# A change to a kernel

A Trainium2 kernel in raw Bass. Each change is traced through the code before it is run; then its result is given, and at the end why.

## The inputs

From the reference program:

~~~python
kernel_name = 'mk_audio_tower_d1_tok_audfeat512_r4_2a58a2'
~~~

The reference program's inputs, by name, type and shape:

~~~text
x: float32 [128, 750, 32]
L0_tok_W: float32 [512, 128]
L0_tok_b: float32 [128]
L0_attn_Wq: float32 [8, 128, 64]
L0_attn_Wk: float32 [8, 128, 64]
L0_attn_Wv: float32 [8, 128, 128]
L0_attn_Wlt: float32 [1024, 128]
L0_ffn_Wr: float32 [128, 8]
L0_ffn_br: float32 [8]
L0_ffn_W1: float32 [8, 128, 512]
L0_ffn_b1: float32 [8, 512]
L0_ffn_W2: float32 [8, 512, 128]
L0_ffn_b2: float32 [8, 128]
~~~

## The kernel

This version passes the check below. Parts that the changes do not touch are left out, as marked.

~~~python
from contextlib import ExitStack
import concourse.bass as bass
from concourse import mybir
ALU = mybir.AluOpType
ACT = mybir.ActivationFunctionType
F32 = mybir.dt.float32
F32R = mybir.dt.float32r
I32 = mybir.dt.int32
AX_X = mybir.AxisListType.X
P = 128
B, L, FEAT = 128, 750, 32
PATCH, STRIDE = 16, 8
S = (L - PATCH) // STRIDE + 1
D = 128
H, E = 8, 64
NE, FF = 8, 512
FC = FF // P
EPS = 1e-5
T = B * S
ROW = STRIDE * FEAT
NROW = S + 1
KC = ROW // P
GB = 4
NG = B // GB
GT = GB * S
HH = H // 2
UN = 2 * GB
# ... lines 28 to 30 left out
RT = CT // P
NT = T // P
TURNS = 4
LAG_P = 2
AC = H * D // P
# ... lines 36 to 39 left out
TILES = 2 * T // TT + NE - 1
# ... lines 41 to 47 left out
XRING = 4
WB = FC * 2 * D
SETUP = 11
assert 2 * T % TT == 0 and T % CT == 0 and GT <= 512 and HH * S == GT and H * S * D == S * H * D
def at_least(eng, sem, value):
    if isinstance(value, int) and value <= 0:
        return
    eng.wait_ge(sem, value)
def back(g, k, lag):
    k -= lag
    while k < 0:
        g, k = g - 1, k + UN
    return g, k
def exists(g):
    return not isinstance(g, int) or 0 <= g < NG
def build(nc, x, tok_w, tok_b, wq, wk, wv, wlt, wr, br, w1, b1, w2, b2, out):
    ax_dram = nc.dram_tensor("ax_scratch", (T * H * D,), F32, kind="Internal").ap()
# ... lines 65 to 67 left out
    ax_in = ax_dram.rearrange("(b f h i) -> b f h i", f=D, h=H, i=S)
    ax_rows = ax_dram.rearrange("(t c) -> t c", c=H * D)
    x_rows = x.rearrange("b l f -> b (l f)")
    with ExitStack() as ctx, nc.allow_non_contiguous_dma("biases once"):
        def sb(name, shape, dt=F32, stack=ctx):
            return stack.enter_context(nc.sbuf_tensor(name, shape, dt))
        def sem(name):
            return ctx.enter_context(nc.semaphore(name))
        ident = sb("ident", [P, P])
        center = sb("center", [P, P])
        average = sb("average", [P, 1])
        ones = sb("ones", [P, P])
        before = sb("before", [P, P])
# ... lines 81 to 95 left out
        power = sb("power", [P, GB])
        rank = sb("rank", [P, RT, NE])
        arow0 = sb("arow0", [P, RT, H * D])
        raw = arow0[:].rearrange("p r n -> p (r n)")
        hch0 = sb("hch0", [D, CT])
        first = ExitStack()
        tokw = sb("tokw", [P, 2 * KC, D], stack=first)
        tokb = sb("tokb", [D, 1], stack=first)
        pair_h = sb("pair_h", [D, H, D], F32R, stack=first)
        pair_l = sb("pair_l", [D, H, D], F32R, stack=first)
        wv_h = sb("wv_h", [D, H, D], F32R, stack=first)
        wv_l = sb("wv_l", [D, H, D], F32R, stack=first)
        w1last_b = sb("w1last_b", [P, NE // 2 * FF], stack=first)
# ... lines 109 to 119 stand in the diff
        xtok_h = sb("xtok_h", [S, 2, GB, D], F32R, stack=first)
        xtok_l = sb("xtok_l", [S, 2, GB, D], F32R, stack=first)
        z = sb("z", [D, 2, GB, H, S], stack=first)
        peak = sb("peak", [S, 2, HH], stack=first)
        cent = sb("cent", [S, 2, HH, S], stack=first)
        expo = sb("expo", [S, 2, HH, S], stack=first)
        total = sb("total", [S, 2, HH], stack=first)
        inv = sb("inv", [S, 2, HH], stack=first)
        prob = sb("prob", [S, 2, HH, S], stack=first)
        probT_h = sb("probT_h", [S, 2, HH, S], F32R, stack=first)
        probT_l = sb("probT_l", [S, 2, HH, S], F32R, stack=first)
        mix_room = w2s[:].rearrange("p e n -> p (e n)")
        mix_h, mix_l = (mix_room[:, j * H * GT:(j + 1) * H * GT].rearrange("d (h b i) -> d h b i", h=H, b=GB)
                        for j in (0, 1))
        val = sb("val", [D, 2, GB, HH, S], stack=first)
        w1last_a = w2room[:].rearrange("p e n -> p (e n)")[:, 2 * H * GT:2 * H * GT + NE // 2 * FF]
        w1last = (w1last_a, w1last_b[:])
        wv_raw = val[:].rearrange("d a b h i -> d (a b h i)")[:, 0:H * D].rearrange("d (h f) -> d h f", h=H)
        first.close()
# ... lines 139 to 143 left out
        arow = [arow0, sb("arow1", [P, RT, H * D], stack=second)]
# ... lines 145 to 195 left out
        bank = [ctx.enter_context(nc.psum_tensor(f"bank{i}", [P, 512], F32)) for i in range(8)]
        front_ps, score_ps, probT_ps, mix_ps, val_ps = bank[0:2], bank[2:4], bank[4:6], bank[6], bank[7]
        turn_ps, proj_ps, tok_ps, res_ps = (bank[0], bank[1], bank[4], bank[7]), bank[2], bank[3], bank[3]
        count_ps, logit_ps = bank[5], bank[6]
        lg_ps = logit_ps[:, 0:RT * (NE + 1)].rearrange("p (r e) -> p r e", r=RT)
        cum_ps, ntile_ps, row_ps = res_ps[:, 0:NE], res_ps[:, 64:64 + NE], bank[6][0:1, 0:2 * TILES]
        xt_ps, hid_ps, y_ps, yt_ps = bank[0], bank[1:5], bank[5:7], bank[7]
        ws_small, ws_tok, ws_qk, ws_v, ws_lt, ws_1, ws_2 = (sem(n) for n in (
            "ws_small", "ws_tok", "ws_qk", "ws_v", "ws_lt", "ws_1", "ws_2"))
        cs = sem("cs")
        qkT_done, qkT_kept, pair_done, pair_kept = (sem(n) for n in ("qkT_done", "qkT_kept", "pair_done", "pair_kept"))
        split_v, split_lt, high_kept, low_kept, split_c = (sem(n) for n in (
            "split_v", "split_lt", "high_kept", "low_kept", "split_c"))
# ... lines 209 to 216 stand in the diff
        score_done, peak_kept, cent_kept, exp_kept, total_kept, inv_kept = (sem(n) for n in (
            "score_done", "peak_kept", "cent_kept", "exp_kept", "total_kept", "inv_kept"))
        prob_kept, probT_done, probTh_kept, probTl_kept = (sem(n) for n in (
            "prob_kept", "probT_done", "probTh_kept", "probTl_kept"))
        mix_done, mixh_kept, mixl_kept, val_done, val_kept = (sem(n) for n in (
            "mix_done", "mixh_kept", "mixl_kept", "val_done", "val_kept"))
        val_out = [sem("val_out0"), sem("val_out1")]
        a_in = [sem("a_in0"), sem("a_in1")]
        aT_done, aTh_kept, aTl_kept, proj_done, h1_kept = (sem(n) for n in (
            "aT_done", "aTh_kept", "aTl_kept", "proj_done", "h1_kept"))
        wrc_done, wrc_kept, lean_kept, square_kept, var2_kept, rstd2_kept, shift_kept = (sem(n) for n in (
            "wrc_done", "wrc_kept", "lean_kept", "square_kept", "var2_kept", "rstd2_kept", "shift_kept"))
        lg_done, route, mask_kept, gap_kept, gapexp_kept, count_done, posi_kept = (sem(n) for n in (
            "lg_done", "route", "mask_kept", "gap_kept", "gapexp_kept", "count_done", "posi_kept"))
        trow_kept, res_done, res_kept, goal_kept = (sem(n) for n in (
            "trow_kept", "res_done", "res_kept", "goal_kept"))
        scattered = [sem("scattered0"), sem("scattered1")]
        passed, counted, entries_kept, listed = (sem(n) for n in ("passed", "counted", "entries_kept", "listed"))
        padi_kept, holds_kept = sem("padi_kept"), sem("holds_kept")
        table, pads_in, spares_in = (sem(n) for n in ("table", "pads_in", "spares_in"))
        tile_in = [sem(f"tile_in{i}") for i in range(XRING)]
        w1_in, w2_in = ([sem(f"{n}{i}") for i in (0, 1)] for n in ("w1_in", "w2_in"))
        xt_done, xh_kept, xl_kept = (sem(n) for n in ("xt_done", "xh_kept", "xl_kept"))
        hid_done, hidh_kept, hidl_kept, part_done = (sem(n) for n in ("hid_done", "hidh_kept", "hidl_kept", "part_done"))
        yT_kept, yt_done, ytok_kept = (sem(n) for n in ("yT_kept", "yt_done", "ytok_kept"))
        y_out = [sem("y_out0"), sem("y_out1")]
        y_in = [sem(f"y_in{i}") for i in range(FIN)]
        sum1_kept, sum2_kept = sem("sum1_kept"), sem("sum2_kept")
        out_sent = [sem(f"out_sent{i}") for i in range(FIN)]
# ... lines 246 to 249 left out
        mm = nc.tensor.matmul
        def three(dst, wh, wl, vh, vl, start, stop):
            mm(dst, wh, vh, start=start, stop=False)
            mm(dst, wh, vl, start=False, stop=False)
            return mm(dst, wl, vh, start=False, stop=stop)
        def steps_first(eng, step):
            for g in (0, 1):
                for k in range(UN):
                    step(g, k, 0, g)
            with eng.Fori(1, NG // 2 - 1) as i:
                for q in (0, 1):
                    for k in range(UN):
                        step(2 * i + q, k, i, q)
            for g in (NG - 2, NG - 1):
                for k in range(UN):
# ... lines 265 to 294 left out
        def pool_waits(*waits):
            for sm, v in waits:
                at_least(nc.gpsimd, sm, v)
            nc.gpsimd.sem_inc(passed, 1)
# ... lines 299 to 304 left out
        def first_part_computed(eng):
            eng.wait_ge(h_out, 16 * NG)
            eng.wait_ge(val_kept, H * NG)
# ... lines 308 to 312 left out
        def _(sp):
            def load_x(g, i, q):
                at_least(sp, xT_done, KC * (g - 1))
                if isinstance(g, int):
                    src = x_rows[g * GB:(g + 1) * GB, 0:NROW * ROW]
                else:
                    src = x_rows[bass.ds(g * GB, GB), 0:NROW * ROW]
                sp.dma_start(xin[:, q], src.rearrange("b (r c) -> r b c", c=ROW)).then_inc(x_in[q], 16)
            def store_h(g):
                at_least(sp, h_kept, g + 1)
                dst = h_dram[:, g * GT:(g + 1) * GT] if isinstance(g, int) else h_dram[:, bass.ds(g * GT, GT)]
                sp.dma_start(dst, hT[:]).then_inc(h_out, 16)
# ... lines 325 to 338 left out
            def step(g, k, i, q):
                nxt = g + 1
                if k == 2 and exists(g + 2):
                    load_x(g + 2, i + 1, q)
                if k == 3 and exists(nxt):
                    store_h(nxt)
                if isinstance(g, int) and g == NG - 1 and k == 0:
                    sp.wait_ge(low_kept, NE)
                    for half in (0, 1):
                        sp.wait_ge(val_out[half], 16 * (CT // GT + 1))
                    load_a(0, 0, 0)
                gv, h = back(g, k, LAG_V)
                if h % HH == HH - 1 and exists(gv):
                    half = h // HH
                    at_least(sp, val_kept, H * gv + h + 1)
                    dst = ax_in[gv * GB:(gv + 1) * GB] if isinstance(gv, int) else ax_in[bass.ds(gv * GB, GB)]
# ... lines 355 to 360 left out
            def chunk(c, i, q, more):
# ... lines 362 to 407 left out
            def rows(ap, c, first):
                sl = slice(first + c * CT, first + (c + 1) * CT) if isinstance(c, int) else bass.ds(c * CT + first, CT)
# ... lines 410 to 417 left out
        def _(pool):
            count = [0]
            def const(ins):
                count[0] += 1
                ins.then_inc(cs, 1)
                return count[0]
            const(pool.memset(ident[:], 0.0))
            const(pool.memset(average[:], 1.0 / D))
            const(pool.memset(center[:], -1.0 / D))
            const(pool.memset(power[:], -0.5))
            const(pool.memset(ones[:], 1.0))
            const(pool.memset(before[:], 1.0))
            pool.wait_ge(cs, count[0])
            const(pool.affine_select(out=ident[:], in_=ident[:], compare_op=ALU.not_equal, fill=1.0, base=0,
                                     pattern=[[-1, P]], channel_multiplier=1))
            const(pool.affine_select(out=center[:], in_=center[:], compare_op=ALU.not_equal, fill=1.0 - 1.0 / D,
# ... lines 434 to 439 left out
            def low_w(src, high, low, n):
                pool.wait_ge(high_kept, n + 1)
                nc.gpsimd.tensor_tensor(low, src, high.bitcast(F32), ALU.subtract).then_inc(low_kept, 1)
            def scale_prob(g, k):
                n = UN * g + k
                at_least(pool, inv_kept, n + 1)
                at_least(pool, exp_kept, n + 1)
                at_least(pool, probT_done, n - 1)
                nc.gpsimd.tensor_tensor(prob[:, k % 2], expo[:, k % 2],
# ... lines 449 to 469 stand in the diff
                    pool.dma_start(raw, w1.rearrange("e d f -> d e f")).then_inc(ws_1, 16)
                    for half in (0, 1):
                        pool.dma_start(w1last[half].rearrange("p (e f) -> p e f", e=NE // 2),
                                       w1[NE // 2 * half:NE // 2 * (half + 1), D - 1, :].partition_broadcast(P)
                                       ).then_inc(ws_last, 16)
                    pool.wait_ge(ws_1, 16)
                    pool.dma_start(raw[D - 1:D, :], b1.rearrange("(o e) f -> o (e f)", o=1)).then_inc(ws_b1, 16)
                if isinstance(g, int) and g == 1:
                    if k == 0:
# ... lines 479 to 482 left out
                    nc.gpsimd.tensor_tensor(raw[0:D - 1, at], raw[0:D - 1, at],
                                            w1last[k // (NE // 2)][0:D - 1, base_at:base_at + FF], ALU.subtract).then_inc(w1_based, 1)
# ... lines 485 to 492 left out
            def lay(ins):
                laid[0] += 1
                ins.then_inc(goal_kept, 1)
# ... lines 496 to 520 left out
            def root2(c, q):
                pool_waits((var2_kept, c + 1), (trow_kept, 2 * c - 2), (mask_kept, c - 1))
                nc.gpsimd.tensor_tensor(rstdB[:, q], varB[:], power[:], ALU.pow).then_inc(rstd2_kept, 1)
            def set_goals(c, q):
                pool_waits((scattered[q], 16 * 2 * RT * (c // 2) if isinstance(c, int) else 8 * 2 * RT * (c - q)))
                mine = trow[:, q, :, :, D:D + 1].bitcast(I32)
                nc.gpsimd.tensor_scalar(mine, mine, 2 * CT, None, ALU.add).then_inc(goal_kept, 1)
            def scatter(c, q, first, last):
                if first == 0:
                    pool_waits((goal_kept, LAID + c + 1), (trow_kept, 2 * c + 2), (posi_kept, c + 1))
                for choice, r in [(k // RT, k % RT) for k in range(first, last)]:
# ... lines 532 to 534 left out
            def chunk(c, i, q, more):
# ... lines 536 to 547 left out
            def tile(n, i, q):
                m = n - 1
                if is_tile(m):
                    b = (q - 1) % XRING
                    pool_waits((tile_in[b], 16 * ((m // XRING if isinstance(m, int) else i - int(q == 0)) + 1)),
# ... lines 553 to 558 left out
            def add_second(c, i, q):
                at_least(pool, sum1_kept, c + 1)
                nc.gpsimd.tensor_tensor(osb[:, q], osb[:, q], yin[:, q, 1], ALU.add).then_inc(sum2_kept, 1)
            blocks(pool, NCH, FIN, add_second)
        @block.scalar
        def _(act):
            A = nc.scalar.activation
            act.dma_start(tokb[:], tok_b.rearrange("(d o) -> d o", o=1)).then_inc(ws_small, 16)
            act.dma_start(raw[:, 0:H * E], wq.rearrange("h d e -> d h e")).then_inc(ws_qk, 16)
            act.dma_start(raw[:, H * E:2 * H * E], wk.rearrange("h d e -> d h e")).then_inc(ws_qk, 16)
            act.dma_start(wrs[:], wr).then_inc(ws_small, 16)
            act.dma_start(brs[:], br.partition_broadcast(P)).then_inc(ws_small, 16)
            act.dma_start(raw[:, 2 * H * E:2 * H * E + AC * D], wlt.rearrange("(c p) d -> p c d", p=P)).then_inc(ws_lt, 16)
            act.wait_ge(cs, 9)
            def keep_xT(g, c):
                at_least(act, xT_done, KC * g + c + 1)
                at_least(act, h_done, g)
# ... lines 576 to 600 stand in the diff
                A(z[:, q, :, h, :], front_ps[h % 2][:, 0:GT].rearrange("d (b j) -> d b j", b=GB),
                  ACT.Copy).then_inc(z_kept, 1)
            for c in range(KC):
# ... lines 604 to 613 stand in the diff
                more = exists(g + 1)
                gt, kt = back(g, k, LAG_TK)
                if exists(gt):
                    n = UN * gt + kt
                    at_least(act, probT_done, n + 1)
                    at_least(act, mix_done, n - 1)
                    A(probT_h[:, kt % 2], probT_ps[kt % 2][0:S, 0:GT].rearrange("j (h i) -> j h i", h=HH),
                      ACT.Copy).then_inc(probTh_kept, 1)
                if more:
# ... lines 623 to 629 stand in the diff
                    if exists(g):
                        n = UN * g + k
                        at_least(act, cent_kept, n + 1)
                        at_least(act, prob_kept, n - 1)
                        A(expo[:, k % 2], cent[:, k % 2], ACT.Exp, scale=1.0 / E).then_inc(exp_kept, 1)
                def keep_mix():
                    gm, km = back(g, k, LAG_M)
                    if exists(gm):
                        n = UN * gm + km
                        half, b = km // GB, km % GB
                        at_least(act, mix_done, n + 1)
                        at_least(act, val_done, H * gm + HH * half - HH)
                        A(mix_h[:, half * HH:(half + 1) * HH, b, :],
                          mix_ps[:, 0:GT].rearrange("d (h i) -> d h i", h=HH), ACT.Copy).then_inc(mixh_kept, 1)
                if k == 1:
                    exponentials()
                if more:
# ... lines 647 to 651 left out
                if k != 1:
                    exponentials()
                gv, h = back(g, k, LAG_V)
                if exists(gv):
                    a = H * gv + h
                    half = h // HH
                    at_least(act, val_done, a + 1)
                    if h % HH == 0:
                        at_least(act, val_out[half], 16 * gv)
# ... lines 661 to 673 stand in the diff
            steps_first(act, step)
            first_part_computed(act)
            def keep_aTh(c, j):
                m = AC * c + j
                at_least(act, aT_done, m + 1)
                at_least(act, proj_done, m - TURNS + 1)
                A(aT_h[:, j % TURNS], turn_ps[j % TURNS][:], ACT.Copy).then_inc(aTh_kept, 1)
            def keep_squares(c, q, half):
                at_least(act, lean_kept, c + 1)
                at_least(act, rstd2_kept, c)
                for r in range(RT // 2 * half, RT // 2 * (half + 1)):
                    ins = A(square[:, r], tok_ps[:, r * D:(r + 1) * D], ACT.Square, scale=D ** -0.5, bias=lean[:, r:r + 1],
                            accum_out=varB[:, r:r + 1])
                ins.then_inc(square_kept, 1)
            def keep_trow(c, q, half):
# ... lines 689 to 691 left out
                for r in range(RT // 2 * half, RT // 2 * (half + 1)):
                    ins = A(trow[:, q, :, r, 0:D - 1], tok_ps[:, r * D:(r + 1) * D - 1].unsqueeze(1).to_broadcast([P, 2, D - 1]),
                            ACT.Identity, scale=rstdB[:, q, r:r + 1], bias=shift[:, q, r:r + 1])
                ins.then_inc(trow_kept, 1)
            def keep_res(c, q):
# ... lines 697 to 700 left out
                A(dst, tok_ps[:].rearrange("p (r d) -> p r d", r=RT), ACT.Copy).then_inc(res_kept, 1)
            def keep_gapexp(c):
                at_least(act, gap_kept, c + 1)
                A(top[:, 3], top[:, 2], ACT.Exp).then_inc(gapexp_kept, 1)
            for j in range(AC):
                keep_aTh(0, j)
            def chunk(c, i, q, more):
                for j in range(AC):
                    if more:
# ... lines 710 to 718 left out
                    if isinstance(c, int) and c in (1, 2) and j >= AC - 4:
                        act.wait_ge(ws_2, 16 * NE)
                        e = 4 * c + j - AC
                        A(w2split[:, e, :, 0], w2raw[:, e, :, 1], ACT.Copy).then_inc(high_kept, 1)
            steps_second(act, chunk)
            lay_pads(act, range(1, NE, 2))
            def keep_x(n, q):
                at_least(act, xt_done, n + 1)
                at_least(act, hid_done, FC * (n - 1))
                A(x_h[:, q % 2], xt_ps[:], ACT.Copy).then_inc(xh_kept, 1)
            def keep_hid(n, f):
                at_least(act, hid_done, FC * n + f + 1)
                at_least(act, part_done, FC * (n - 1) + f + 1)
                A(hid_h[:, f], hid_ps[f][:], ACT.Relu).then_inc(hidh_kept, 1)
            def keep_yT(m, b):
                at_least(act, part_done, FC * (m + 1))
                at_least(act, yt_done, m - 1)
                A(yT[:, b % 2], y_ps[b % 2][:], ACT.Identity, bias=b2t[:, b:b + 1]).then_inc(yT_kept, 1)
# ... lines 737 to 758 left out
        def _(dve):
            V = nc.vector
            dve.wait_ge(cs, 9)
            for j in range(4):
                dve.wait_ge(qkT_done, j + 1)
                V.tensor_copy(raw[0:E, 2048 + 512 * j:2048 + 512 * (j + 1)], bank[2 + j][0:E, :]).then_inc(qkT_kept, 1)
            def split_pair(j):
                dve.wait_ge(pair_done, j + 1)
                src = bank[6 + j][:].rearrange("p (h d) -> p h d", h=4)
                V.tensor_copy(pair_h[:, 4 * j:4 * j + 4], src).then_inc(qkT_kept, 1)
# ... lines 769 to 799 stand in the diff
            V.tensor_tensor(wv_l[:], wv_raw, wv_h[:].bitcast(F32), ALU.subtract).then_inc(split_v, 1)
            def split_rest(k):
                if k == 0:
                    dve.wait_ge(ws_small, 3 * 16)
                    V.tensor_copy(ones_r[:], ones[:]).then_inc(split_c, 1)
                    V.tensor_copy(before_r[:], before[:]).then_inc(split_c, 1)
                if k == 1:
                    dve.wait_ge(ws_lt, 16)
                    lt = raw[:, 2 * H * E:2 * H * E + AC * D].rearrange("p (c d) -> p c d", c=AC)
                    V.tensor_copy(wlt_h[:], lt).then_inc(split_lt, 1)
                    dve.wait_ge(split_lt, 1)
# ... lines 811 to 816 stand in the diff
                    V.tensor_reduce(total[:, ks % 2], expo[:, ks % 2], AX_X, ALU.add).then_inc(total_kept, 1)
# ... lines 818 to 825 stand in the diff
                    at_least(dve, prob_kept, n - 1)
                    V.reciprocal(inv[:, ks % 2], total[:, ks % 2]).then_inc(inv_kept, 1)
                if exists(g):
                    n = UN * g + k
                    at_least(dve, peak_kept, n + 1)
                    at_least(dve, exp_kept, n - 1)
                    V.tensor_tensor(cent[:, k % 2], sc, peak[:, k % 2].unsqueeze(2).to_broadcast([S, HH, S]),
# ... lines 833 to 848 stand in the diff
                    half, b = km // GB, km % GB
                    at_least(dve, mixh_kept, n + 1)
                    V.tensor_tensor(mix_l[:, half * HH:(half + 1) * HH, b, :],
# ... lines 852 to 860 stand in the diff
            first_part_computed(dve)
            def keep_aTl(c, j):
                at_least(dve, aTh_kept, AC * c + j + 1)
                at_least(dve, proj_done, AC * c + j - TURNS + 1)
                V.tensor_tensor(aT_l[:, j % TURNS], turn_ps[j % TURNS][:], aT_h[:, j % TURNS].bitcast(F32),
                                ALU.subtract).then_inc(aTl_kept, 1)
            def keep_h1(c, i, q):
                at_least(dve, proj_done, AC * (c + 1))
                if isinstance(c, int):
# ... lines 870 to 873 left out
                V.tensor_tensor(h1[:, q], proj_ps[:], hch[q][:], ALU.add).then_inc(h1_kept, 1)
            def keep_lean(c):
                at_least(dve, lg_done, c + 1)
                at_least(dve, square_kept, 2 * c)
                V.tensor_copy(lean[:].unsqueeze(2), lg_ps[:, :, NE:NE + 1]).then_inc(lean_kept, 1)
            def keep_var2(c):
                at_least(dve, square_kept, 2 * c + 2)
                at_least(dve, rstd2_kept, c)
                V.tensor_scalar(varB[:], varB[:], EPS, None, ALU.add).then_inc(var2_kept, 1)
            step_no = [0]
            wide = lambda a: a.unsqueeze(2).to_broadcast([P, RT, NE])
            def link(c, ins):
                step_no[0] += 1
                ins.then_inc(route, 1)
                dve.wait_ge(route, NR * c + step_no[0])
            def take_logits(c, q):
# ... lines 890 to 892 left out
                V.scalar_tensor_tensor(shift[:, q], lean[:], D ** 0.5, rstdB[:, q], ALU.mult, ALU.mult).then_inc(shift_kept, 1)
                link(c, V.tensor_tensor(lg[:], lg_ps[:, :, 0:NE], wide(rstdB[:, q]), ALU.mult))
                link(c, V.tensor_tensor(lg[:], lg[:], brs[:].unsqueeze(1).to_broadcast([P, RT, NE]), ALU.add))
# ... lines 896 to 899 left out
            def first_of_equals(c, which):
                kk = top[:, 4 + which]
                link(c, V.tensor_tensor(key[:], eq[:], rank[:], ALU.mult))
                link(c, V.tensor_reduce(kk, key[:], AX_X, ALU.max))
                link(c, V.tensor_tensor(one[:, 1 - which], rank[:], wide(kk), ALU.is_equal))
            def without_first(c):
                link(c, V.scalar_tensor_tensor(lg[:], one[:, 1], -3.0e38, lg[:], ALU.mult, ALU.add))
            def chosen(c):
                at_least(dve, count_done, c)
                V.tensor_tensor(mask[:], one[:, 0], one[:, 1], ALU.add).then_inc(mask_kept, 1)
                V.tensor_tensor(top[:, 2], top[:, 1], top[:, 0], ALU.subtract).then_inc(gap_kept, 1)
            def weigh(c, q):
# ... lines 912 to 915 left out
                ratio = top[:, 3].unsqueeze(2)
                link(c, V.tensor_scalar(top[:, 6], top[:, 3], 1.0, None, ALU.add))
                link(c, V.reciprocal(gate[1], top[:, 6].unsqueeze(2)))
                V.tensor_tensor(gate[0], gate[1], ratio, ALU.mult)
            def rows_of(c, q):
                at_least(dve, count_done, c + 1)
                link(c, V.tensor_tensor(place[:], count_ps[:, 64:64 + RT * NE].rearrange("p (r e) -> p r e", r=RT),
                                        base[:].unsqueeze(1).to_broadcast([P, RT, NE]), ALU.add))
                link(c, V.tensor_tensor(base[:], count_ps[:, 128:128 + NE], base[:], ALU.add))
                link(c, V.tensor_tensor(seat[:], one[:], place[:].unsqueeze(1).to_broadcast([P, 2, RT, NE]), ALU.mult))
                link(c, V.tensor_reduce(posf[:], seat[:], AX_X, ALU.add))
# ... lines 927 to 933 left out
            def chunk(c, i, q, more):
                after_first = not isinstance(c, int) or c > 0
                keep_h1(c, i, q)
                for j in range(AC):
                    if j == 4:
                        keep_var2(c)
                    if more:
# ... lines 941 to 964 left out
            def then(ins):
                done[0] += 1
                ins.then_inc(route, 1)
                dve.wait_ge(route, NR * NCH + done[0])
            V.tensor_copy(padi[:], base[0:1, :]).then_inc(padi_kept, 1)
            then(V.tensor_tensor(held[:], base[:], ebase[:], ALU.subtract))
            V.tensor_scalar(holds[0:MOST], held[0:MOST], starts[0:MOST, 0:1], None, ALU.is_gt).then_inc(holds_kept, 1)
            dve.wait_ge(counted, 1)
            then(V.tensor_tensor(past[:], tile_no[:].to_broadcast([TILES, NE]), cum_ps[0:TILES], ALU.is_ge))
            then(V.tensor_scalar(jump[:], ntile_ps, -float(TT), float(ROOM), ALU.mult, ALU.add))
            then(V.tensor_reduce(ahead[:], past[:], AX_X, ALU.add))
            then(V.tensor_scalar(entry[:, 0:1], ahead[:], float(NE - 1), None, ALU.min))
            then(V.tensor_tensor(jumps[:], past[:], jump[0:TILES], ALU.mult))
            then(V.tensor_reduce(ahead[:], jumps[:], AX_X, ALU.add))
            then(V.scalar_tensor_tensor(ahead[:], tile_no[:], float(TT), ahead[:], ALU.mult, ALU.add))
# ... lines 980 to 983 left out
            def low_x(n, q):
                at_least(dve, xh_kept, n + 1)
                V.tensor_tensor(x_l[:, q % 2], xt_ps[:], x_h[:, q % 2].bitcast(F32), ALU.subtract).then_inc(xl_kept, 1)
            def low_hid(n, f):
                at_least(dve, hidh_kept, FC * n + f + 1)
                V.scalar_tensor_tensor(hid_l[:, f], hid_ps[f][:], 0.0, hid_h[:, f].bitcast(F32),
                                       ALU.max, ALU.subtract).then_inc(hidl_kept, 1)
            def weigh_y(m, b):
# ... lines 992 to 996 left out
                V.tensor_tensor(ytok[:, b % 2], yt_ps[:].rearrange("p (r d) -> p r d", r=TR),
                                tin[:, b, :, D + 1:D + 2].to_broadcast([P, TR, D]), ALU.mult).then_inc(ytok_kept, 1)
# ... lines 999 to 1010 left out
            def add_first(c, i, q):
# ... lines 1012 to 1014 left out
                V.tensor_tensor(osb[:, q], yin[:, q, 0], res, ALU.add).then_inc(sum1_kept, 1)
# ... lines 1016 to 1018 left out
        def _(pe):
            pe.wait_ge(cs, 9)
            def turn_x(g, c, i, q):
                at_least(pe, z_kept, H * g - 1 + c)
                if c == 0:
                    at_least(pe, x_in[q], 16 * (i + 1))
                for b in range(GB):
                    ins = nc.tensor.transpose(front_ps[c][:, b * NROW:(b + 1) * NROW],
                                              xin[:, q, b, c * P:(c + 1) * P], ident[0:NROW, 0:NROW])
                ins.then_inc(xT_done, 1)
            def embed(g):
                n = 0
                for c in range(KC):
                    at_least(pe, xT_kept, KC * g + c + 1)
                    for late in (0, 1):
                        ins = mm(front_ps[0][:, 0:GT], tokw[:, late * KC + c], xT[:, c, :, late:late + S],
# ... lines 1035 to 1062 stand in the diff
                      True, True).then_inc(z_done, 1)
            for c in range(KC):
                turn_x(0, c, 0, 0)
            pe.wait_ge(ws_tok, 16)
            embed(0)
            pe.wait_ge(ws_qk, 32)
            for j in range(4):
                for m in range(4):
# ... lines 1071 to 1078 stand in the diff
                    h = 4 * j + m
                    qT = raw[0:E, 2048 + h * D:2048 + (h + 1) * D]
# ... lines 1081 to 1088 stand in the diff
            def step(g, k, i, q):
                more = exists(g + 1)
                if exists(g):
                    n = UN * g + k
                    half, b = k // GB, k % GB
                    at_least(pe, z_kept, H * g + (half + 1) * HH)
                    at_least(pe, cent_kept, n - 1)
                    mm(score_ps[k % 2][0:S, 0:GT], xnT[:, q, b * S:(b + 1) * S], z[:, q, b, half * HH:(half + 1) * HH, :],
                       start=True, stop=True).then_inc(score_done, 1)
                if more:
                    if k == 0:
                        turn_x(g + 1, 0, i + q, 1 - q)
# ... lines 1101 to 1107 stand in the diff
                if exists(gm):
                    n = UN * gm + km
                    qm = q if k >= LAG_M else 1 - q
                    at_least(pe, probTl_kept, n + 1)
                    at_least(pe, xtokl_kept, gm + 1)
# ... lines 1113 to 1120 stand in the diff
                    at_least(pe, prob_kept, n + 1)
                    at_least(pe, probTl_kept, n - 1)
# ... lines 1123 to 1130 stand in the diff
                    at_least(pe, val_kept, H * gv + h)
                    three(val_ps[:, 0:GT], wv_h[:, h], wv_l[:, h], mix_h[:, h], mix_l[:, h], True, True).then_inc(val_done, 1)
                if more:
# ... lines 1134 to 1140 stand in the diff
            steps_first(pe, step)
            first_part_computed(pe)
            pe.wait_ge(split_lt, 2)
            pe.wait_ge(split_c, 2)
            def turn_a(c, j, q):
                m = AC * c + j
                if j == 0:
                    if isinstance(c, int):
                        pe.wait_ge(a_in[q], 32 * (c // 2 + 1))
# ... lines 1150 to 1152 left out
                for r in range(RT):
                    ins = nc.tensor.transpose(turn_ps[j % TURNS][:, r * P:(r + 1) * P], arow[q][:, r, j * P:(j + 1) * P], ident[:])
                ins.then_inc(aT_done, 1)
# ... lines 1156 to 1163 left out
            def turn_h(c, q):
# ... lines 1165 to 1167 left out
                for r in range(RT):
                    ins = nc.tensor.transpose(tok_ps[:, r * D:(r + 1) * D], h1[:, q, r * P:(r + 1) * P], ident[:])
                ins.then_inc(res_done, 1)
            def logits(c, q):
                at_least(pe, mask_kept, c)
                for r in range(RT):
                    ins = mm(lg_ps[:, r], h1[:, q, r * P:(r + 1) * P], wrc[:], start=True, stop=True)
                ins.then_inc(lg_done, 1)
            def count(c):
                at_least(pe, mask_kept, c + 1)
                m2 = mask[:].rearrange("p r e -> p (r e)")
                for back_by in range(RT):
                    n = (RT - back_by) * NE
                    mm(count_ps[:, 64 + back_by * NE:64 + RT * NE], before_r[:] if back_by == 0 else ones_r[:], m2[:, 0:n],
                       start=back_by == 0, stop=back_by == RT - 1)
                for r in range(RT):
                    ins = mm(count_ps[:, 128:128 + NE], ones_r[:], mask[:, r], start=r == 0, stop=r == RT - 1)
                ins.then_inc(count_done, 1)
            mm(count_ps[:, 0:NE], center[:], wrs[:], start=True, stop=True).then_inc(wrc_done, 1)
# ... lines 1187 to 1191 left out
            def chunk(c, i, q, more):
                for j in range(AC + LAG_P):
                    if more and j < AC:
# ... lines 1195 to 1200 left out
                    if more and j >= LAG_P:
# ... lines 1202 to 1207 left out
            for k in range(NE):
                mm(cum_ps[:, k:NE], ones[0:MOST, :], holds[0:MOST, 0:NE - k], start=k == 0, stop=k == NE - 1)
            mm(ntile_ps, ones[0:MOST, :], holds[0:MOST, :], start=True, stop=True).then_inc(counted, 1)
            pe.wait_ge(entries_kept, 1)
            for which in (0, 1):
                ins = mm(row_ps[:, which * TILES:(which + 1) * TILES], entry[:, which:which + 1], ident[0:TILES, 0:TILES],
                         start=True, stop=True)
            ins.then_inc(listed, 1)
# ... lines 1216 to 1219 left out
            def turn_tile(n, i, q):
                at_least(pe, tile_in[q % XRING], 16 * (i + q // XRING + 1))
                at_least(pe, xl_kept, n)
                for r in range(TR):
                    ins = nc.tensor.transpose(xt_ps[:, r * P:(r + 1) * P], tin[:, q % XRING, r, 0:D], ident[:])
                ins.then_inc(xt_done, 1)
# ... lines 1226 to 1241 left out
            def turn_y(m, b):
                at_least(pe, yT_kept, m + 1)
                at_least(pe, ytok_kept, m)
                for r in range(TR):
                    ins = nc.tensor.transpose(yt_ps[:, r * D:(r + 1) * D], yT[:, b, r * P:(r + 1) * P], ident[:])
                ins.then_inc(yt_done, 1)
# ... lines 1248 to 1272 left out
def kernel(**inputs):
# ... lines 1274 to 1286 left out
    return r.results[0]["out_0_dram"].reshape(B, S, D)
~~~

## The check

Each version is built for the chip and then run in the instruction-level simulator with its race detector on. The run must end, and the outputs must be finite and agree with the reference within bounds. A version can fail by a data race, a semaphore race, a deadlock, NaN or inf, wrong values, a read of memory that it has not written, or a refusal by the build. The simulator fills memory that was never written with NaN and refuses most reads of bytes that still belong to an earlier tile. The race detector takes semaphore waits and drains, with what follows from them, as order. Queue order serves between TensorE's matmuls and transposes, except in the row-tile case below; on another engine it does not order a compute instruction's write after an earlier compute instruction's read, whatever the distance. It also counts as data races, when nothing orders them, two engines on one PSUM bank and 32-partition quadrant, reads included; two matmuls from different row tiles of one tiling mode into one bank and quadrant; and two Pool instructions in which different Q7 cores both read or both write the same 16 partitions, the cores being counted from each operand's start partition. A wait on an engine's compute instruction covers its earlier compute instructions. Most reads of SBUF or PSUM bytes last written under another tensor's name are refused, padding included.

## Change 1, to the kernel above

~~~diff
--- before.py
+++ after.py
@@ -109,11 +109,11 @@
         xin = sb("xin", [NROW, 2, GB, ROW], stack=first)
         xT = sb("xT", [P, KC, GB, NROW], stack=first)
         hT = sb("hT", [D, GT], stack=first)
-        sqA = sb("sqA", [D, GT], stack=first)
-        hcA = sb("hcA", [D, GT], stack=first)
+        sixes = sb("sixes", [S, GB, 6], stack=first)
+        moments = sb("moments", [S, GB, 2], stack=first)
         varA = sb("varA", [S, GB], stack=first)
         rstdA = sb("rstdA", [S, GB], stack=first)
-        diag = sb("diag", [S, GB, S], stack=first)
+        xtok = sb("xtok", [S, GB, D], stack=first)
         xnT = sb("xnT", [D, 2, GT], stack=first)
         xn_h = sb("xn_h", [D, GT], F32R, stack=first)
         xn_l = sb("xn_l", [D, GT], F32R, stack=first)
@@ -209,8 +209,8 @@
         ws_b1, ws_last, w1_based, ws_b2 = (sem(n) for n in ("ws_b1", "ws_last", "w1_based", "ws_b2"))
         x_in = [sem("x_in0"), sem("x_in1")]
         xT_done, xT_kept, h_done, h_kept, h_out = (sem(n) for n in ("xT_done", "xT_kept", "h_done", "h_kept", "h_out"))
-        hc_done, sq_kept, hcs_kept, var_done, var_kept, rstd_kept, diag_kept, spread_done = (sem(n) for n in (
-            "hc_done", "sq_kept", "hcs_kept", "var_done", "var_kept", "rstd_kept", "diag_kept", "spread_done"))
+        htok_done, sixes_kept, moments_kept, var_kept, rstd_kept, xtok_kept = (sem(n) for n in (
+            "htok_done", "sixes_kept", "moments_kept", "var_kept", "rstd_kept", "xtok_kept"))
         xnT_kept, xnh_kept, xnl_kept, xn_done, xtokh_kept, xtokl_kept = (sem(n) for n in (
             "xnT_kept", "xnh_kept", "xnl_kept", "xn_done", "xtokh_kept", "xtokl_kept"))
         z_done, z_kept = sem("z_done"), sem("z_kept")
@@ -449,21 +449,26 @@
                                         inv[:, k % 2].unsqueeze(2).to_broadcast([S, HH, S]), ALU.mult).then_inc(prob_kept, 1)
             def root(g):
                 at_least(pool, var_kept, g + 1)
-                at_least(pool, diag_kept, g)
+                at_least(pool, xtok_kept, g)
                 nc.gpsimd.tensor_tensor(rstdA[:], varA[:], power[0:S, :], ALU.pow).then_inc(rstd_kept, 1)
-            def low_xn(g, q):
-                at_least(pool, xnh_kept, g + 1)
-                at_least(pool, z_done, H * g)
-                nc.gpsimd.tensor_tensor(xn_l[:], xnT[:, q], xn_h[:].bitcast(F32), ALU.subtract).then_inc(xnl_kept, 1)
+            def high_xtok(g, q):
+                pool_waits((xtok_kept, g + 1), (mix_done, UN * (g - 1)))
+                nc.gpsimd.tensor_copy(xtok_h[:, q], xtok[:]).then_inc(xtokh_kept, 1)
+            def low_xtok(g, q):
+                at_least(pool, xtokh_kept, g + 1)
+                nc.gpsimd.tensor_tensor(xtok_l[:, q], xtok[:], xtok_h[:, q].bitcast(F32), ALU.subtract).then_inc(xtokl_kept, 1)
             root(0)
-            low_xn(0, 0)
+            high_xtok(0, 0)
+            low_xtok(0, 0)
             def step(g, k, i, q):
                 if k == 2 and exists(g + 1):
                     root(g + 1)
-                if k == 3 and exists(g + 1):
-                    low_xn(g + 1, 1 - q)
                 if exists(g):
                     scale_prob(g, k)
+                if k == 4 and exists(g + 1):
+                    high_xtok(g + 1, 1 - q)
+                if k == 5 and exists(g + 1):
+                    low_xtok(g + 1, 1 - q)
                 if isinstance(g, int) and g == 0 and k == 3:
                     pool.wait_ge(pair_kept, 2)
                     pool.wait_ge(split_lt, 2)
@@ -576,25 +581,18 @@
                 A(xT[:, c], front_ps[c][:, 0:GB * NROW].rearrange("p (b r) -> p b r", b=GB), ACT.Copy).then_inc(xT_kept, 1)
             def keep_h(g):
                 at_least(act, h_done, g + 1)
-                at_least(act, hc_done, g)
+                at_least(act, htok_done, g)
                 at_least(act, h_out, 16 * g)
                 A(hT[:], front_ps[0][:, 0:GT], ACT.Identity, bias=tokb[:]).then_inc(h_kept, 1)
-            def keep_sq(g):
-                at_least(act, hc_done, g + 1)
-                at_least(act, var_done, g)
-                A(sqA[:], front_ps[1][:, 0:GT], ACT.Square).then_inc(sq_kept, 1)
-            def keep_hc(g):
-                at_least(act, xnT_kept, g)
-                A(hcA[:], front_ps[1][:, 0:GT], ACT.Copy).then_inc(hcs_kept, 1)
             def keep_xnh(g, q):
-                at_least(act, xnT_kept, g + 1)
+                at_least(act, xn_done, g + 1)
                 at_least(act, z_done, H * g)
                 at_least(act, xnl_kept, g)
-                A(xn_h[:], xnT[:, q], ACT.Copy).then_inc(xnh_kept, 1)
-            def keep_xtokh(g, q):
+                A(xn_h[:], front_ps[0][:, 0:GT], ACT.Copy).then_inc(xnh_kept, 1)
+            def keep_xnT(g, q):
                 at_least(act, xn_done, g + 1)
-                at_least(act, mix_done, UN * (g - 1))
-                A(xtok_h[:, q], front_ps[1][0:S, :].rearrange("t (b d) -> t b d", b=GB), ACT.Copy).then_inc(xtokh_kept, 1)
+                at_least(act, score_done, UN * (g - 1))
+                A(xnT[:, q], front_ps[0][:, 0:GT], ACT.Copy).then_inc(xnT_kept, 1)
             def keep_z(g, h, q):
                 at_least(act, z_done, H * g + h + 1)
                 at_least(act, score_done, UN * (g - 1))
@@ -604,10 +602,8 @@
                 keep_xT(0, c)
             act.wait_ge(ws_small, 3 * 16)
             keep_h(0)
-            keep_sq(0)
-            keep_hc(0)
             keep_xnh(0, 0)
-            keep_xtokh(0, 0)
+            keep_xnT(0, 0)
             for h in range(H):
                 keep_z(0, h, 0)
             def step(g, k, i, q):
@@ -623,7 +619,8 @@
                     if k == 0:
                         keep_xT(g + 1, 0)
                     if k == 4:
-                        keep_xtokh(g + 1, 1 - q)
+                        keep_xnh(g + 1, 1 - q)
+                        keep_xnT(g + 1, 1 - q)
                     for h in Z_FIRST.get(k, ()):
                         keep_z(g + 1, h, 1 - q)
                 def exponentials():
@@ -661,13 +658,8 @@
                     A(val[:, half, :, h % HH, :], val_ps[:, 0:GT].rearrange("f (b i) -> f b i", b=GB),
                       ACT.Copy).then_inc(val_kept, 1)
                 if more:
-                    if k == 1:
-                        keep_sq(g + 1)
-                        keep_hc(g + 1)
                     for h in Z_THEN.get(k, ()):
                         keep_z(g + 1, h, 1 - q)
-                if k == 3 and more:
-                    keep_xnh(g + 1, 1 - q)
                 if isinstance(g, int) and g == 1:
                     act.wait_ge(w1_based, k + 1)
                     A(w1_h[:, k * FF:(k + 1) * FF], raw[:, k * FF:(k + 1) * FF], ACT.Copy).then_inc(high_kept, 1)
@@ -769,31 +761,39 @@
                 dve.wait_ge(qkT_kept, 5 + j)
                 V.tensor_tensor(pair_l[:, 4 * j:4 * j + 4], src, pair_h[:, 4 * j:4 * j + 4].bitcast(F32),
                                 ALU.subtract).then_inc(pair_kept, 1)
+            def keep_sixes(g):
+                at_least(dve, htok_done, g + 1)
+                for b in range(GB):
+                    ins = V.bn_stats(sixes[:, b], front_ps[1][0:S, b * D:(b + 1) * D])
+                ins.then_inc(sixes_kept, 1)
+            def keep_moments(g):
+                for b in range(GB):
+                    ins = V.bn_aggr(moments[:, b], sixes[:, b])
+                ins.then_inc(moments_kept, 1)
             def keep_var(g):
-                at_least(dve, var_done, g + 1)
+                dve.wait_ge(moments_kept, g + 1)
                 at_least(dve, rstd_kept, g)
-                V.tensor_scalar(varA[:], front_ps[0][0:S, 0:GB], EPS, None, ALU.add).then_inc(var_kept, 1)
-            def keep_diag(g):
+                V.tensor_scalar(varA[:].unsqueeze(2), moments[:, :, 1:2], EPS, None, ALU.add).then_inc(var_kept, 1)
+            def keep_xtok(g):
                 at_least(dve, rstd_kept, g + 1)
-                at_least(dve, spread_done, g)
-                V.tensor_tensor(diag[:], ident[0:S, 0:S].unsqueeze(1).to_broadcast([S, GB, S]),
-                                rstdA[:].unsqueeze(2).to_broadcast([S, GB, S]), ALU.mult).then_inc(diag_kept, 1)
-            def keep_xnT(g, q):
-                at_least(dve, spread_done, g + 1)
-                at_least(dve, hcs_kept, g + 1)
-                at_least(dve, score_done, UN * (g - 1))
-                V.tensor_tensor(xnT[:, q], front_ps[0][:, 0:GT], hcA[:], ALU.mult).then_inc(xnT_kept, 1)
-            def keep_xtokl(g, q):
-                at_least(dve, xtokh_kept, g + 1)
-                at_least(dve, mix_done, UN * (g - 1))
-                V.tensor_tensor(xtok_l[:, q], front_ps[1][0:S, :].rearrange("t (b d) -> t b d", b=GB),
-                                xtok_h[:, q].bitcast(F32), ALU.subtract).then_inc(xtokl_kept, 1)
+                at_least(dve, xn_done, g)
+                at_least(dve, xtokl_kept, g)
+                for b in range(GB):
+                    ins = V.tensor_scalar(xtok[:, b], front_ps[1][0:S, b * D:(b + 1) * D], moments[:, b, 0:1],
+                                          rstdA[:, b:b + 1], ALU.subtract, ALU.mult)
+                ins.then_inc(xtok_kept, 1)
+            def keep_xnl(g):
+                at_least(dve, xnT_kept, g + 1)
+                at_least(dve, z_done, H * g)
+                V.tensor_tensor(xn_l[:], front_ps[0][:, 0:GT], xn_h[:].bitcast(F32), ALU.subtract).then_inc(xnl_kept, 1)
+            keep_sixes(0)
+            dve.wait_ge(sixes_kept, 1)
+            split_pair(0)
+            keep_moments(0)
             keep_var(0)
-            split_pair(0)
-            keep_diag(0)
+            keep_xtok(0)
             split_pair(1)
-            keep_xnT(0, 0)
-            keep_xtokl(0, 0)
+            keep_xnl(0)
             dve.wait_ge(ws_v, 16)
             V.tensor_copy(wv_h[:], wv_raw).then_inc(split_v, 1)
             dve.wait_ge(split_v, 1)
@@ -811,6 +811,8 @@
                     V.tensor_tensor(wlt_l[:], lt, wlt_h[:].bitcast(F32), ALU.subtract).then_inc(split_lt, 1)
             def step(g, k, i, q):
                 gs, ks = back(g, k, LAG_S)
+                if k == 2 and exists(g + 1):
+                    keep_sixes(g + 1)
                 if exists(gs):
                     n = UN * gs + ks
                     at_least(dve, exp_kept, n + 1)
@@ -818,8 +820,12 @@
                 sc = score_ps[k % 2][0:S, 0:GT].rearrange("i (h j) -> i h j", h=HH)
                 if exists(g):
                     n = UN * g + k
+                    if k == 2 and exists(g + 1):
+                        at_least(dve, sixes_kept, g + 2)
                     at_least(dve, score_done, n + 1)
                     V.tensor_reduce(peak[:, k % 2], sc, AX_X, ALU.max).then_inc(peak_kept, 1)
+                if k == 2 and exists(g + 1):
+                    keep_moments(g + 1)
                 if exists(gs):
                     n = UN * gs + ks
                     at_least(dve, total_kept, n + 1)
@@ -833,16 +839,16 @@
                                     ALU.subtract).then_inc(cent_kept, 1)
                 if k == 2 and exists(g + 1):
                     keep_var(g + 1)
+                if k == 3 and exists(g + 1):
+                    keep_xtok(g + 1)
                 gt, kt = back(g, k, LAG_TK)
                 if exists(gt):
                     n = UN * gt + kt
                     at_least(dve, probTh_kept, n + 1)
                     V.tensor_tensor(probT_l[:, kt % 2], probT_ps[kt % 2][0:S, 0:GT].rearrange("j (h i) -> j h i", h=HH),
                                     probT_h[:, kt % 2].bitcast(F32), ALU.subtract).then_inc(probTl_kept, 1)
-                if k == 3 and exists(g + 1):
-                    keep_xnT(g + 1, 1 - q)
                 if k == 4 and exists(g + 1):
-                    keep_xtokl(g + 1, 1 - q)
+                    keep_xnl(g + 1)
                 gm, km = back(g, k, LAG_M)
                 if exists(gm):
                     n = UN * gm + km
@@ -852,9 +858,6 @@
                                     mix_ps[:, 0:GT].rearrange("d (h i) -> d h i", h=HH),
                                     mix_h[:, half * HH:(half + 1) * HH, b, :].bitcast(F32),
                                     ALU.subtract).then_inc(mixl_kept, 1)
-                if exists(g + 1):
-                    if k == 2:
-                        keep_diag(g + 1)
                 if isinstance(g, int) and g == 0:
                     split_rest(k)
             steps_first(dve, step)
@@ -1035,28 +1038,20 @@
                                  start=(n == 0), stop=(n == 2 * KC - 1))
                         n += 1
                 ins.then_inc(h_done, 1)
-            def centre(g):
+            def turn_first(g):
                 at_least(pe, h_kept, g + 1)
-                mm(front_ps[1][:, 0:GT], center[:], hT[:], start=True, stop=True).then_inc(hc_done, 1)
-            def variance(g):
-                at_least(pe, sq_kept, g + 1)
                 for b in range(GB):
-                    ins = mm(front_ps[0][0:S, b:b + 1], sqA[:, b * S:(b + 1) * S], average[:, 0:1], start=True, stop=True)
-                ins.then_inc(var_done, 1)
-            def spread(g):
-                at_least(pe, diag_kept, g + 1)
-                mm(front_ps[0][:, 0:GT], ones[0:S, :], diag[:], start=True, stop=True).then_inc(spread_done, 1)
-            def turn_xn(g, q):
-                at_least(pe, xnT_kept, g + 1)
+                    ins = nc.tensor.transpose(front_ps[1][0:S, b * D:(b + 1) * D], hT[:, b * S:(b + 1) * S], ident[:])
+                ins.then_inc(htok_done, 1)
+            def turn_xn(g):
+                at_least(pe, xtok_kept, g + 1)
                 for b in range(GB):
-                    ins = nc.tensor.transpose(front_ps[1][0:S, b * D:(b + 1) * D], xnT[:, q, b * S:(b + 1) * S], ident[:])
+                    ins = nc.tensor.transpose(front_ps[0][:, b * S:(b + 1) * S], xtok[:, b], ident[0:S, 0:S])
                 ins.then_inc(xn_done, 1)
             def make_z(g, h):
                 if h == 0:
-                    at_least(pe, xnh_kept, g + 1)
+                    at_least(pe, xnT_kept, g + 1)
                     at_least(pe, xnl_kept, g + 1)
-                if h == 1:
-                    at_least(pe, xtokl_kept, g + 1)
                 if h >= 2:
                     at_least(pe, z_kept, H * g + h - 1)
                 three(front_ps[h % 2][:, 0:GT], pair_h[:, h], pair_l[:, h], xn_h[:], xn_l[:],
@@ -1071,8 +1066,7 @@
                     o = (4 * j + m) * E
                     ins = nc.tensor.transpose(bank[2 + j][0:E, m * D:(m + 1) * D], raw[:, o:o + E], ident[:])
                 ins.then_inc(qkT_done, 1)
-            centre(0)
-            variance(0)
+            turn_first(0)
             pe.wait_ge(qkT_kept, 4)
             for j in range(2):
                 for m in range(4):
@@ -1081,8 +1075,7 @@
                     kT = raw[0:E, 2048 + (H + h) * D:2048 + (H + h + 1) * D]
                     ins = mm(bank[6 + j][:, m * D:(m + 1) * D], qT, kT, start=True, stop=True)
                 ins.then_inc(pair_done, 1)
-            spread(0)
-            turn_xn(0, 0)
+            turn_xn(0)
             pe.wait_ge(pair_kept, 2)
             for h in range(H):
                 make_z(0, h)
@@ -1101,7 +1094,7 @@
                     if k == 1:
                         embed(g + 1)
                     if k == 4:
-                        turn_xn(g + 1, 1 - q)
+                        turn_xn(g + 1)
                     for h in Z_FIRST.get(k, ()):
                         make_z(g + 1, h)
                 gm, km = back(g, k, LAG_M)
@@ -1113,8 +1106,6 @@
                     at_least(pe, mixl_kept, n)
                     three(mix_ps[:, 0:GT], xtok_h[:, qm, km % GB], xtok_l[:, qm, km % GB],
                           probT_h[:, km % 2], probT_l[:, km % 2], True, True).then_inc(mix_done, 1)
-                if more and k == 2:
-                    variance(g + 1)
                 gt, kt = back(g, k, LAG_T)
                 if exists(gt):
                     n = UN * gt + kt
@@ -1123,8 +1114,6 @@
                     for m in range(HH):
                         ins = nc.tensor.transpose(probT_ps[kt % 2][0:S, m * S:(m + 1) * S], prob[:, kt % 2, m], ident[0:S, 0:S])
                     ins.then_inc(probT_done, 1)
-                if more and k == 3:
-                    spread(g + 1)
                 gv, h = back(g, k, LAG_V)
                 if exists(gv):
                     at_least(pe, mixl_kept, UN * gv + (h // HH + 1) * GB)
@@ -1134,7 +1123,7 @@
                     if k == 0:
                         turn_x(g + 1, 1, i + q, 1 - q)
                     if k == 1:
-                        centre(g + 1)
+                        turn_first(g + 1)
                     for h in Z_THEN.get(k, ()):
                         make_z(g + 1, h)
             pe.wait_ge(split_v, 2)
~~~

### Trace

1. Hunks in diff order.
 - Tiles: `sqA`, `hcA`, `diag` go; `sixes` [92,4,6], `moments` [92,4,2], `xtok` [92,4,128] arrive (S = 92, GT = 368).
 - Semaphores: eight names go, six arrive.
 - Pool: `low_xn` goes; `high_xtok`/`low_xtok` run at k = 4 and 5.
 - ACT: `keep_sq`, `keep_hc`, `keep_xtokh` go; `keep_xnh`/`keep_xnT` read bank 0 at k = 4.
 - DVE: `keep_sixes`, `keep_moments`, `keep_var` at k = 2, `keep_xtok` at k = 3, `keep_xnl` at k = 4.
 - PE: `turn_first` (hT to bank 1) at the end of k = 1, `turn_xn` (xtok to bank 0) at k = 4; `centre`, `variance`, `spread` go.

2. Space and names. Per partition, 1472·3 = 4416 bytes leave and 96 + 32 + 2048 = 2176 arrive, so the first stack shrinks by 2240. Later first-stack tiles, `val` included, move down. The printed part of `first_part_computed` waits `h_out` 512 and `val_kept` 256. Lines 308 to 312, line 139 onwards and SP's guards are left out, so the wait for the last `val_out` reads cannot be settled here. Removed names are gone from every printed use; `center` and `ones` keep theirs.

3. Arithmetic and shapes. `turn_first` transposes hT[:, 92 columns] with the full `ident` into `front_ps[1][0:92, b*128..]`: four blocks, 512 fp32, one bank. `bn_stats` gives six numbers per 128 features, `bn_aggr` mean and variance. `keep_var` adds EPS to `moments[:, :, 1:2]`, and `keep_xtok` computes (x − mean)·rstd with two fp32 [92,1] pointer scalars, which the Trainium skill's VectorE page asks to share a dtype. `turn_xn` transposes [92,128] with `ident[0:S, 0:S]` back to [128,92] blocks. This is the same LayerNorm.

4. Operands. DVE reads one PSUM tensor per instruction: `keep_xnl` takes `front_ps[0]` and SBUF `xn_h`. Pool touches only SBUF `xtok`, `xtok_h`, `xtok_l`, all starting at partition 0, so each core keeps the same 16 partitions. A Pool copy into F32R is new here; Pool already writes F32R in the removed `low_xn`. The Trainium skill does not say how that copy rounds; the subtraction uses the stored value.

5. Is DVE ordered with itself over `sixes`? Group 0: `dve.wait_ge(sixes_kept, 1)` precedes `keep_moments(0)`. Group g+1: `at_least(dve, sixes_kept, g + 2)` precedes `keep_moments(g + 1)`; g = 0 waits 2, g = 15 waits 17, g = 30 waits 32. The rewrite by `keep_sixes(g+1)` follows the read by `keep_moments(g)` because `keep_var(g)` waited `moments_kept` g+1 on DVE. Ordered both ways.

6. `moments`: `keep_xtok(g)` reads it, `keep_moments(g+1)` rewrites it. DVE has no direct wait on its own `xtok_kept`. However, `keep_sixes(g+1)` waits `htok_done` g+2, PE issues that transpose after `turn_xn(g)`, and that one waited `xtok_kept` g+1. The chain through PE supplies the order.

7. `varA`, `rstdA`, `xtok`. `keep_var(g)` waits `rstd_kept` g. `root(g)` waits `var_kept` g+1 and `xtok_kept` g. `keep_xtok(g)` waits `rstd_kept` g+1, `xn_done` g (PE read) and `xtokl_kept` g (both Pool reads, the low one being later). For g = 1 each older count is 1, met by group 0.

8. `xtok_h`/`xtok_l`, two slots. `high_xtok(g, q)` waits `mix_done` 8(g−1), so the mixes of group g−2, which used slot q, are over; g = 0 and 1 skip it lawfully. `low_xtok` waits Pool's own `xtokh_kept` g+1. A rewrite of slot q after Pool's read two groups back follows from `xtok_kept` g+1, since `keep_xtok` waited `xtokl_kept` g. PE's mix keeps `at_least(pe, xtokl_kept, gm + 1)`.

9. Bank 0 in one group: transposes of x, ACT's `keep_xT` read, embed, `keep_h` read, `turn_xn` write, ACT reads twice, DVE reads, z writes of even h, each followed by ACT's `keep_z` read. `turn_first` waits `h_kept` before PE reaches `turn_xn`. ACT waits `xn_done` g+1. DVE waits `xnT_kept` g+1, after both ACT reads, so they never share the bank. `make_z` at h = 0 waits `xnT_kept` and `xnl_kept`. No overlap remains.

10. Bank 1: ACT's `keep_xT` read precedes embed through `xT_kept`, hence precedes `turn_first`. DVE then reads alone in `keep_sixes` and `keep_xtok`. The removed `xtokl_kept` wait at h = 1 protected this bank; is it still protected? `turn_xn` waits `xtok_kept`, and z of odd h comes later on PE behind h = 0. The removal costs nothing.

11. `xn_h`, `xn_l`, `xnT`. `keep_xnh` waits `z_done` H·g and `xnl_kept` g; `keep_xnl` waits `z_done` H·g; `keep_xnT` waits `score_done` 8(g−1), freeing slot q from group g−2. Scores wait `z_kept`, a later ACT instruction than `keep_xnT`. `hT`: `keep_h(g)` waits `htok_done` g and `h_out` 16g.

12. Other uses of removed waits. DVE's `total` rewrite still follows its reciprocal through exp's `prob_kept` wait and Pool's `inv_kept`; `peak` is ordered through PE's `cent_kept` wait; `probT_l` through ACT's `mix_done` wait. None leaned on `spread_done` or `hcs_kept`.

13. Deadlock in the prologue: PE `turn_first(0)`, DVE sixes, `split_pair(0)` (PE pairs need only `qkT_kept` 4), var, Pool root, xtok, PE `turn_xn(0)`, ACT xnh and xnT, DVE xnl, PE z. It is acyclic.

14. Deadlock in steps. DVE at the start of k = 2 waits for the end of PE's step 1. Could PE step 1 need DVE step 2? Nearly everything DVE signals there comes after its peak wait on score 2, which PE issues after step 1; only `sixes_kept` and `total_kept` come earlier, and DVE alone waits on them. `keep_xtok` at k = 3 waits Pool's root, placed before `scale_prob(g,2)` as before, and the old `keep_diag` waited for it even earlier, at k = 2.

15. At k = 4 ACT waits `turn_xn`, early in PE's step; PE's first z waits ACT's `xnT_kept`, which stands after ACT's `probT_done` wait. If LAG_TK equalled LAG_T and h = 0 sat in `Z_FIRST[4]`, that would be a cycle. Those values are left out; PE uses LAG_T and the keepers a separate LAG_TK, which suggests a later keep. DVE step 4 needs only earlier exponentials, since cent precedes exp within a step. Pool at k = 4 waits mixes of the previous group, for which PE needs no Pool step beyond those done.

16. Forecast: no printed line shows a fault. The riskiest new access is DVE's read of bank 0 in `keep_xnl` beside ACT's reads; `at_least(dve, xnT_kept, g + 1)` closes it. Residual doubt lies in the hidden lags and the shifted `val`. A pass is expected.

Verdict before the run: it passes the check (chance of passing: 82 in 100).

### Result

The version passed the check. It also gave the right result on a Trainium2 chip.

## Why change 1 passed

A near version failed with a data race:

~~~text
PsumBankConflict: PSUM bank conflict (core 0): DVE READ(bank0) and the earlier Activation READ(bank0) both use PSUM bank 0, partitions 0-31, and nothing orders them: the earlier instruction is Activation instruction #11 and engine DVE is only synchronized with Activation instructions through #10.
Prior Instruction I-2181 : ACT Activation wait:S[xn_done]>=1 out=[dt.float32@xnT_set:[[736, 128], [1, 368]]] in=[dt.float32@bank0_set:[[512, 128], [1, 368]], 0, 1, 0] func=ActivationFunctionType.Copy  update:S[xnT_kept]++1
[cut]
~~~

From that version to this one:

~~~diff
--- before.py
+++ after.py
@@ -784,5 +784,5 @@
                 ins.then_inc(xtok_kept, 1)
             def keep_xnl(g):
-                at_least(dve, xnh_kept, g + 1)
+                at_least(dve, xnT_kept, g + 1)
                 at_least(dve, z_done, H * g)
                 V.tensor_tensor(xn_l[:], front_ps[0][:, 0:GT], xn_h[:].bitcast(F32), ALU.subtract).then_inc(xnl_kept, 1)
~~~

The easiest place to break is bank 0 at the hand-over from tokens back to features. After `turn_xn`, three instructions read `front_ps[0][:, 0:GT]`: ACT's copies into `xn_h` and then `xnT`, and DVE's subtraction in `keep_xnl`. The subtraction needs only `xn_h` as data, so waiting for that copy looks sufficient.

The near version did that with `at_least(dve, xnh_kept, g + 1)`. Its message names the pair: the ACT copy updating `xnT_kept` is Activation instruction #11, while DVE is synchronized only through #10, which by the printed order is the `xn_h` copy. Both are reads, and nothing orders them.

The present line, `at_least(dve, xnT_kept, g + 1)`, waits for the later ACT copy. By the checker's rule that a wait on an engine's compute instruction covers its earlier compute instructions, it also covers the write of `xn_h`. PE's overwrite by z is held by the waits on `xnT_kept` and `xnl_kept` at h = 0.

The deciding rule stands in the message and in the Trainium skill's PSUM page: two engines on one bank and quadrant collide, reads against reads included. That page measured ScalarE-read with VectorE-read raising the error on every execute when the streams overlapped. The near version on a chip: not run.

The trace in hindsight. The forecast was right. Step 9 decided it: "DVE waits `xnT_kept` g+1, after both ACT reads", and step 16 names the same line as the riskiest access, which is where the near version failed. One count in step 1 is false: `var_kept` and `rstd_kept` stand in both the old and the new list of semaphores, so six names go and four arrive, which changes nothing in the forecast. The other recounts agree: 4416 bytes leave and 2176 arrive, 2240 less; `sixes_kept` waits of 2, 17 and 32; `mix_done` skipped for g = 0 and 1.

Step 2 (the waits before the second stack) and step 15 (`LAG_T`, `LAG_TK`, `Z_FIRST`) rested on left-out lines. The pass settles these for the checker: no race over reused bytes and no cycle. The chip result shows that the values, the Pool copy into F32R included, came out right there.

To carry over. When a change makes two engines read one PSUM bank, check that the second engine waits for the first engine's last read of that bank, not merely for the one whose result it consumes.
